# A change to a kernel

A Trainium2 kernel in raw Bass. Each change is traced through the code before it is run; then its result is given, and at the end why.

## The inputs

From the reference program:

~~~python
kernel_name = 'mk_metaformer_d1_conv_nchw384_r4_c982e1'
~~~

The reference program's inputs, by name, type and shape:

~~~text
x: float32 [4, 96, 56, 56]
L0_conv_w_v: float32 [96, 1, 3, 3]
L0_conv_b_v: float32 [96]
L0_conv_w_q: float32 [96, 1, 3, 3]
L0_conv_b_q: float32 [96]
L0_conv_w_k: float32 [96, 1, 3, 3]
L0_conv_b_k: float32 [96]
L0_conv_w_off1: float32 [96, 1, 3, 3]
L0_conv_b_off1: float32 [96]
L0_conv_ln_g: float32 [96]
L0_conv_ln_b: float32 [96]
L0_conv_w_off2: float32 [2, 96]
L0_conv_w_out: float32 [96, 96]
L0_ffn_gate_w: float32 [96, 4]
L0_ffn_gate_b: float32 [4]
L0_ffn_w1: float32 [4, 96, 384]
L0_ffn_b1: float32 [4, 384]
L0_ffn_w2: float32 [4, 384, 96]
L0_ffn_b2: float32 [4, 96]
~~~

## The kernel

This version passes the check below. Parts that the changes do not touch are left out, as marked.

~~~python
import concourse.bass as bass
from concourse import mybir
from contextlib import ExitStack
BATCH, C, H, W = 4, 96, 56, 56
PIX = H * W
HK, WK = H // 2, W // 2
SAMPLES = HK * WK
HEADS, HC = 12, 32
CH_PER_HEAD = C // HEADS
QUARTERS = HC // CH_PER_HEAD
QPIX = PIX // QUARTERS
SCALE = HC ** -0.5
EXPERTS, HID = 4, 4 * C
LN1_EPS, OFF_EPS, LN2_EPS = 1e-6, 1e-5, 1e-5
TP = 112
NT = PIX // TP
GRP = 4
NG = NT // GRP
GPIX = GRP * TP
SP = 98
NS = SAMPLES // SP
YPIX = QPIX // 2
NY = PIX // YPIX
HCH = 128
NCH = EXPERTS * HID // HCH
CPE = HID // HCH
TAPS = 9
PAIRS = PIX // 2
ODD_BASE = PAIRS + 1
TABLE_ROWS = ODD_BASE + PAIRS
ACT_JOBS = ([("xT", g) for g in range(NG)] + [("xc", g) for g in range(NG)]
# ... lines 32 to 36 left out
DVE_JOBS = ([("offs", 0)] + [("kv", g) for g in range(QUARTERS)] + [("y", g) for g in range(NY)]
            + [("score", 0)])
NA, ND = len(ACT_JOBS), len(DVE_JOBS)
DVE_STEPS = 154
CHUNKS = NG * NCH
OUTPUTS = NG * EXPERTS
OUTPUT_EVERY = 4.7
FREE_OUTPUTS = EXPERTS
NORM_DVE = 4
AT = {"xT": 0, "xc": 7, "offT": 14, "keyT": 18, "offc": 20, "offs": 22, "valT": 38,
      "kv": 58, "mix": 58, "y": 59, "x1T": 62, "x1c": 69, "score": 75, "gateT": 80}
def build(nc, t, out):
    f32, f32r, i32 = mybir.dt.float32, mybir.dt.float32r, mybir.dt.int32
    ALU, ACT, AX = mybir.AluOpType, mybir.ActivationFunctionType, mybir.AxisListType
    table = nc.dram_tensor("value_table", (TABLE_ROWS, 2 * C), f32, kind="Internal").ap()
    gates = nc.dram_tensor("gate_rows", (BATCH * NG, EXPERTS * GPIX), f32, kind="Internal").ap()
    with ExitStack() as ctx:
        def sb(name, shape, dt=f32):
            return ctx.enter_context(nc.sbuf_tensor(name, shape, dt))
        def pb(name, shape):
            return ctx.enter_context(nc.psum_tensor(name, shape, f32))
        def sem(name):
            return ctx.enter_context(nc.semaphore(name))
        ident = sb("ident", [128, 128])
        head_mask = sb("head_mask", [C, C])
        ref = sb("ref", [SP, NS, 2])
# ... lines 63 to 75 left out
        xT = sb("xT", [TP, NT, C])
        valT = xT
# ... lines 78 to 80 left out
        val = big[0:C, :].rearrange("c (h w) -> c h w", h=H)
        got = big[0:SP, 0:NS * 4 * C].rearrange("p (n r a c) -> p n r a c", n=NS, r=2, a=2)
        xc = big[0:C, :]
        query = sb("query", [C, H, W])
        key = sb("key", [C, HK, WK])
        keyT = sb("keyT", [SP, NS, C])
        vs = sb("vs", [SP, NS, C])
        off_area = sb("off_area", [128, 2, 2 * SAMPLES])
        off = off_area[0:C, 0, 0:SAMPLES].rearrange("c (h w) -> c h w", h=HK)
        offT = off_area[0:SP, 0, SAMPLES:SAMPLES + NS * C].rearrange("p (n c) -> p n c", n=NS)
        offg = off_area[0:C, 1, 0:SAMPLES]
        kv = off_area[0:C, 0, 0:QUARTERS * QUARTERS * C].rearrange("c (q k d) -> c q k d", q=QUARTERS, k=QUARTERS)
        mix = off_area[0:C, 1, 0:QUARTERS * QUARTERS * C].rearrange("c (q k d) -> c q k d", q=QUARTERS, k=QUARTERS)
# ... lines 94 to 102 left out
        pz = sb("pz", [SP, NS, 2])
# ... lines 104 to 106 left out
        gt = sb("gt", [SP, NS, 2])
# ... lines 108 to 120 left out
        gateT = sb("gateT", [NT * EXPERTS, TP])
        x1 = sb("x1", [C, 2, PIX])
# ... lines 123 to 127 left out
        res = sb("res", [C, 2, GPIX])
        pa = [pb(f"pa{i}", [128, 512]) for i in range(2)]
        pd = [pb(f"pd{i}", [128, 512]) for i in range(2)]
        ph = [pb(f"ph{i}", [128, 512]) for i in range(2)]
        py = [pb(f"py{i}", [128, 512]) for i in range(2)]
# ... lines 133 to 136 left out
        act_done = sem("act_done")
        dve_full = sem("dve_full")
        dve_done = sem("dve_done")
        dve_step = sem("dve_step")
        x_stats = sem("x_stats")
        x_normed = sem("x_normed")
        x_normed_act = sem("x_normed_act")
        pad_zero = sem("pad_zero")
        off_conv = sem("off_conv")
        key_conv = sem("key_conv")
        val_conv = sem("val_conv")
        query_conv = sem("query_conv")
        off_normed = sem("off_normed")
        pos_raw = sem("pos_raw")
        pos_tanh = sem("pos_tanh")
        rows_ready = sem("rows_ready")
        table_out = sem("table_out")
# ... lines 154 to 156 left out
        x1_stats = sem("x1_stats")
        x1_normed = sem("x1_normed")
        x1_normed_act = sem("x1_normed_act")
        x1_kept = sem("x1_kept")
# ... lines 161 to 167 left out
        hid_act = sem("hid_act")
        hid_used = sem("hid_used")
        ye_ready = sem("ye_ready")
        pool_step = sem("pool_step")
        res_ready = sem("res_ready")
        res_out = [sem(f"res_out{i}") for i in range(2)]
        consts = [(ident, "ident"), (head_mask, "head_mask"), (ref, "ref"), (conv_w, "conv_w"),
                  (conv_b, "conv_b"), (ln_gb, "ln_gb"), (woff2, "woff2"), (wout, "wout"),
                  (gate_w, "gate_w"), (b1, "b1"), (b2, "b2"), (w1.rearrange("c (e h) -> c e h", e=EXPERTS), "w1"), (w2, "w2")]
        NCONST = 16 * (len(consts) + 1)
        def aj(name, g=0):
            return ACT_JOBS.index((name, g)) + 1
        def dj(name, g=0):
            return DVE_JOBS.index((name, g)) + 1
        x_rows = t["x"].rearrange("b c h w -> (b c) (h w)")
        out_rows = out.rearrange("b c h w -> (b c) (h w)")
        def wait(eng, semaphore, value):
            if not (isinstance(value, int) and value <= 0):
                eng.wait_ge(semaphore, value)
        def half(b):
            return (b % 2) * PIX
        blk = ctx.enter_context(nc.Block())
        @blk.sync
        def _(sp):
            for dst, name in consts:
                sp.dma_start(dst if name == "w1" else dst[:], t[name]).then_inc(consts_in, 16)
            sp.dma_start(gate_b[:, :], t["gate_b"].to_broadcast([TP, EXPERTS])).then_inc(consts_in, 16)
            sp.wait_ge(pad_zero, 1)
            flat = table.rearrange("r c -> (r c)")
            for start in (PIX * C, TABLE_ROWS * 2 * C - C):
                sp.dma_start(flat[start:start + C].rearrange("(c o) -> c o", o=1), xpad[:, 0, 0:1]).then_inc(table_edge, 16)
            def load_x(b):
                wait(sp, x1_kept, b)
                wait(sp, act_done, (b - 1) * NA + aj("x1T", NG - 1) if b else 0)
                sp.dma_start(x[:, :], x_rows[b * C:(b + 1) * C, :]).then_inc(x_in, 16)
            def store_table(b):
                sp.wait_ge(act_done, b * NA + aj("valT", NG - 1))
                odd = ODD_BASE * 2 * C - C
                for start in (0, odd):
                    sp.dma_start(flat[start:start + PIX * C].rearrange("(p k) -> p k", p=TP),
                                 valT[:, :, :].rearrange("p t c -> p (t c)")).then_inc(table_out, 16)
            def store_gates(b):
                sp.wait_ge(act_done, b * NA + aj("gateT"))
                sp.dma_start(gates[b * NG:(b + 1) * NG, :].rearrange("g (r p) -> (g r) p", p=TP), gateT[:, :]).then_inc(gate_out, 16)
            def load_gates(b, g):
                if g == 0:
                    sp.wait_ge(gate_out, 16 * (b + 1))
                for k in range(2):
                    sp.wait_ge(ye_ready, FREE_OUTPUTS + b * OUTPUTS + EXPERTS * (g - 1) + 2 * k + 2)
                    sp.dma_start(gate_all[:, 2 * k:2 * k + 2, :].rearrange("c e p -> c (e p)"),
                                 gates[b * NG + g:b * NG + g + 1, 2 * k * GPIX:(2 * k + 2) * GPIX].to_broadcast([C, 2 * GPIX])).then_inc(gate_in[k], 16)
            def store_result(b, g):
                sp.wait_ge(res_ready, 1 + b * NG + g + 1)
                sp.dma_start(out_rows[b * C:(b + 1) * C, g * GPIX:(g + 1) * GPIX], res[:, g % 2, :]).then_inc(res_out[g % 2], 16)
            load_x(0)
            store_table(0)
            store_gates(0)
            for b in range(BATCH):
                load_gates(b, 0)
                if b < BATCH - 1:
                    load_x(b + 1)
                for g in range(NG):
                    if g < NG - 1:
                        load_gates(b, g + 1)
                    if g == 3 and b < BATCH - 1:
                        store_table(b + 1)
                    store_result(b, g)
                if b < BATCH - 1:
                    store_gates(b + 1)
            sp.wait_ge(res_out[0], BATCH * 16 * ((NG + 1) // 2))
            sp.wait_ge(res_out[1], BATCH * 16 * (NG // 2))
        @blk.tensor
        def _(pe):
            def act_bank(b, name, g=0):
                j = aj(name, g) - 1
                wait(pe, act_done, b * NA + j - 1)
                return pa[j % 2]
            def dve_bank(b, name, g=0):
                j = dj(name, g) - 1
                wait(pe, dve_done, b * ND + j - 1)
                return pd[j % 2]
            def transposes(bank, ins, size, n):
                for k, piece in enumerate(ins):
                    last = nc.tensor.transpose(bank[0:n, k * size:(k + 1) * size], piece, ident[0:size, 0:size])
                return last
            def channels_back(b, name, normed, normed_act):
                for g in range(NG):
                    if g < NORM_DVE:
                        pe.wait_ge(normed, b * NORM_DVE + g + 1)
                    else:
                        pe.wait_ge(normed_act, b * (NG - NORM_DVE) + g - NORM_DVE + 1)
                    bank = act_bank(b, name, g)
                    transposes(bank, [xT[:, GRP * g + k, :] for k in range(GRP)], TP, C).then_inc(act_full, 1)
            def attention(b, experts_to):
                experts_to(AT["xT"])
                pe.wait_ge(x_in, b * 16 + 16)
# ... lines 264 to 269 left out
                for name, src, ready in (("offT", offf, off_conv), ("keyT", keyf, key_conv)):
                    experts_to(AT[name])
                    pe.wait_ge(ready, b + 1)
                    for g in range(2):
                        bank = act_bank(b, name, g)
                        transposes(bank, [src[:, (4 * g + k) * SP:(4 * g + k + 1) * SP] for k in range(4)], C, SP).then_inc(act_full, 1)
                experts_to(AT["offc"])
                pe.wait_ge(off_normed, b + 1)
                for g in range(2):
                    bank = act_bank(b, "offc", g)
                    transposes(bank, [offT[:, 4 * g + k, :] for k in range(4)], SP, C).then_inc(act_full, 1)
                experts_to(AT["offs"])
                pe.wait_ge(act_done, b * NA + aj("offc", 1))
                bank = dve_bank(b, "offs")
                for k in range(NS):
                    last = nc.tensor.matmul(bank[0:SP, 2 * k:2 * k + 2], offg[:, k * SP:(k + 1) * SP], woff2[:, :], start=True, stop=True)
                last.then_inc(dve_full, 1)
                experts_to(AT["valT"])
                pe.wait_ge(val_conv, b + 1)
                valf = val.rearrange("c h w -> c (h w)").rearrange("c (p t) -> c t p", t=NT)
                for g in range(NG):
# ... lines 291 to 294 left out
                for q in range(QUARTERS):
                    pe.wait_ge(sampled, b * QUARTERS + q + 1)
                    bank = dve_bank(b, "kv", q)
                    for h in range(2):
                        last = nc.tensor.matmul(bank[0:C, 0:QUARTERS * C], vs[:, 2 * q + h, :], keyq[:, h], start=(h == 0), stop=(h == 1))
                    last.then_inc(dve_full, 1)
                experts_to(AT["mix"])
                for q in range(QUARTERS):
                    pe.wait_ge(dve_done, b * ND + dj("kv", q))
                    bank = act_bank(b, "mix", q)
                    for k in range(QUARTERS):
                        last = nc.tensor.matmul(bank[0:C, k * C:(k + 1) * C], kv[:, q, k, :], wout[:, :], start=True, stop=True)
                    last.then_inc(act_full, 1)
                experts_to(AT["y"])
                pe.wait_ge(query_conv, b + 1)
                queryf = query[:, :, :].rearrange("c h w -> c (h w)")
                for n in range(NY):
                    q, h = n // 2, n % 2
                    pe.wait_ge(act_done, b * NA + aj("mix", q))
                    bank = dve_bank(b, "y", n)
                    for k in range(QUARTERS):
                        last = nc.tensor.matmul(bank[0:C, 0:YPIX], mix[:, q, k, :], queryf[:, k * QPIX + h * YPIX:k * QPIX + (h + 1) * YPIX],
                                                start=(k == 0), stop=(k == QUARTERS - 1))
                    last.then_inc(dve_full, 1)
                experts_to(AT["x1T"])
                for g in range(NG):
                    pe.wait_ge(dve_done, b * ND + dj("y", min(NY - 1, ((g + 1) * GPIX - 1) // YPIX)))
                    bank = act_bank(b, "x1T", g)
                    transposes(bank, [x[:, (GRP * g + k) * TP:(GRP * g + k + 1) * TP] for k in range(GRP)], C, TP).then_inc(act_full, 1)
                experts_to(AT["x1c"])
                channels_back(b, "x1c", x1_normed, x1_normed_act)
                experts_to(AT["score"])
                pe.wait_ge(act_done, b * NA + aj("x1c", NG - 1))
                bank = dve_bank(b, "score")
                for k in range(NT):
                    last = nc.tensor.matmul(bank[0:TP, EXPERTS * k:EXPERTS * (k + 1)], xc[:, k * TP:(k + 1) * TP], gate_w[:, :], start=True, stop=True)
                last.then_inc(dve_full, 1)
                experts_to(AT["gateT"])
                pe.wait_ge(gate_ready, b + 1)
                bank = act_bank(b, "gateT")
                transposes(bank, [gate[:, :, :, :].rearrange("p g e s -> p (g e s)")], TP, NT * EXPERTS).then_inc(act_full, 1)
            def experts(b):
                issued = [0]
                def second(k):
                    g, c = k // NCH, k % NCH
                    e, j = c // CPE, c % CPE
                    pe.wait_ge(hid_act, b * CHUNKS + k + 1)
                    if j == 0:
                        pe.wait_ge(ye_ready, FREE_OUTPUTS + b * OUTPUTS + g * EXPERTS + e - 1)
                    nc.tensor.matmul(py[e % 2][0:C, 0:GPIX], w2[:, c, :], hid[:, k % 3, :], start=(j == 0), stop=(j == CPE - 1)).then_inc(hid_used, 1)
                def issue_to(end):
                    while issued[0] < end:
                        k = issued[0]
                        g, c = k // NCH, k % NCH
                        if c == 0:
                            pe.wait_ge(x_split, b * NG + g + 1)
                        if k >= 2:
                            pe.wait_ge(hid_act, b * CHUNKS + k - 1)
                        cols = slice(c * HCH, (c + 1) * HCH)
                        px = bass.ds(half(b) + g * GPIX, GPIX)
                        bank = ph[k % 2][:, 0:GPIX]
                        nc.tensor.matmul(bank, w1_hi[:, cols], xh[:, px], start=True, stop=False)
                        nc.tensor.matmul(bank, w1_hi[:, cols], xl[:, px], start=False, stop=False)
                        nc.tensor.matmul(bank, w1_lo[:, cols], xh[:, px], start=False, stop=True).then_inc(hid_full, 1)
                        if k >= 1:
                            second(k - 1)
                        issued[0] += 1
                        if issued[0] == CHUNKS:
                            second(k)
                return issue_to
# ... lines 365 to 373 left out
        def _(act):
            def empty(b, name, g, dst, n, size, scale=1.0):
                j = aj(name, g) - 1
                act.wait_ge(act_full, b * NA + j + 1)
                src = pa[j % 2][0:n, 0:size]
                if len(dst.shape) == 3:
                    src = src.rearrange("p (a c) -> p a c", a=dst.shape[1])
                nc.scalar.activation(dst, src, ACT.Copy, scale=scale).then_inc(act_done, 1)
            def normalise(b, stats, normed):
                act.wait_ge(stats, b + 1)
                for k in range(NORM_DVE * GRP, NT):
                    last = nc.scalar.activation(xT[:, k, :], xT[:, k, :], ACT.Identity, bias=shift[0:TP, k:k + 1], scale=rstd[0:TP, k:k + 1])
                    if k % GRP == GRP - 1:
                        last.then_inc(normed, 1)
            def attention(b, experts_to):
                experts_to(AT["xT"])
                for g in range(NG):
                    empty(b, "xT", g, xT[:, GRP * g:GRP * (g + 1), :], TP, GRP * C)
                experts_to(AT["xc"])
                normalise(b, x_stats, x_normed_act)
                for g in range(NG):
                    r = g * GPIX // W
                    empty(b, "xc", g, xpad[:, 1 + r:1 + r + GPIX // W, 1:1 + W], C, GPIX)
                experts_to(AT["offT"])
                for g in range(2):
                    empty(b, "offT", g, offT[:, 4 * g:4 * g + 4, :], SP, 4 * C)
                experts_to(AT["keyT"])
                for g in range(2):
                    empty(b, "keyT", g, keyT[:, 4 * g:4 * g + 4, :], SP, 4 * C, scale=SCALE)
                experts_to(AT["offc"])
                for g in range(2):
                    j = aj("offc", g) - 1
                    act.wait_ge(act_full, b * NA + j + 1)
                    nc.scalar.activation(offg[:, g * 4 * SP:(g + 1) * 4 * SP], pa[j % 2][0:C, 0:4 * SP], ACT.Gelu, bias=ln_gb[:, 1:2], scale=ln_gb[:, 0:1]).then_inc(act_done, 1)
                experts_to(AT["valT"])
                for g in range(NG):
                    empty(b, "valT", g, valT[:, GRP * g:GRP * (g + 1), :], TP, GRP * C)
                act.wait_ge(pos_raw, b + 1)
                nc.scalar.activation(pt[:, :, :], pz[:, :, :], ACT.Tanh).then_inc(pos_tanh, 1)
                experts_to(AT["mix"])
                for q in range(QUARTERS):
                    empty(b, "mix", q, mix[:, q, :, :], C, QUARTERS * C)
                experts_to(AT["x1T"])
                for g in range(NG):
                    empty(b, "x1T", g, xT[:, GRP * g:GRP * (g + 1), :], TP, GRP * C)
                experts_to(AT["x1c"])
                normalise(b, x1_stats, x1_normed_act)
                for g in range(NG):
                    empty(b, "x1c", g, xc[:, g * GPIX:(g + 1) * GPIX], C, GPIX)
                experts_to(AT["score"] + 1)
                act.wait_ge(score_ready, b + 1)
                nc.scalar.activation(ex[:, :, :], sc[:, :, :], ACT.Exp).then_inc(score_exp, 1)
                experts_to(AT["gateT"])
                empty(b, "gateT", 0, gateT[:, :], NT * EXPERTS, TP)
            def experts(b):
                done = [0]
                def gelus_to(end):
                    while done[0] < end:
                        k = done[0]
                        act.wait_ge(hid_full, b * CHUNKS + k + 1)
                        nc.scalar.activation(hid[:, k % 3, :], ph[k % 2][:, 0:GPIX], ACT.Gelu, bias=b1[:, k % NCH:k % NCH + 1]).then_inc(hid_act, 1)
                        done[0] += 1
                return gelus_to
            act.wait_ge(pad_zero, 1)
            act.wait_ge(consts_in, NCONST)
            attention(0, lambda n: None)
            with act.Fori(0, BATCH - 1) as b:
# ... lines 441 to 445 left out
        def _(dve):
            v = nc.vector
            n = [0]
            def step(ins):
                n[0] += 1
                ins.then_inc(dve_step, 1)
                return n[0]
            nc.vector.memset(xpad[:], 0.0).then_inc(pad_zero, 1)
            nc.vector.memset(ye[:, :, 0:1], 0.0).then_inc(ye_ready, FREE_OUTPUTS)
            dve.wait_ge(consts_in, NCONST)
            w1f = w1
            v.tensor_copy(w1_hi[:, :], w1f).then_inc(dve_step, 1)
            dve.wait_ge(dve_step, 1)
            v.tensor_tensor(w1_lo[:, :], w1f, w1_hi[:, :].bitcast(f32), ALU.subtract).then_inc(weights_split, 1)
            BASE = 1
            def attention(b, turn):
                def need(count):
                    dve.wait_ge(dve_step, b * DVE_STEPS + BASE + count)
                def link(ins):
                    need(step(ins))
                def statistics(np_, nt, eps):
                    S = lambda k: st[0:np_, 0:nt, k]
                    A = lambda m: m[0:np_, 0:nt]
                    step(v.tensor_tensor(A(sa), S(1), S(4), ALU.add))
                    step(v.tensor_tensor(A(sd), S(1), S(4), ALU.subtract))
                    link(v.tensor_tensor(A(sv), S(2), S(5), ALU.add))
                    step(v.tensor_scalar(A(mean), A(sa), 0.5, None, ALU.mult))
                    step(v.tensor_tensor(A(sd), A(sd), A(sd), ALU.mult))
                    link(v.tensor_scalar(A(sv), A(sv), 1.0 / C, eps, ALU.mult, ALU.add))
                    link(v.scalar_tensor_tensor(A(sv), A(sd), 0.25, A(sv), ALU.mult, ALU.add))
                    link(v.tensor_scalar(A(si), A(sv).bitcast(i32), 1, None, ALU.logical_shift_right))
                    link(v.tensor_scalar(A(rstd).bitcast(i32), A(si), -1.0, float(0x5F3759DF), ALU.mult, ALU.add))
                    for _ in range(3):
                        link(v.scalar_tensor_tensor(A(su), A(sv), -0.5, A(rstd), ALU.mult, ALU.mult))
                        link(v.tensor_tensor(A(su), A(su), A(rstd), ALU.mult))
                        link(v.scalar_tensor_tensor(A(rstd), A(su), 1.5, A(rstd), ALU.add, ALU.mult))
                    turn(1.9)
                def norm_tokens(name, eps, stats, normed):
                    for g in range(NG):
                        dve.wait_ge(act_done, b * NA + aj(name, g))
                        for k in range(GRP * g, GRP * (g + 1)):
                            last = v.bn_stats(st[0:TP, k, :], xT[:, k, :])
                        turn(0.7)
                    link(last)
                    statistics(TP, NT, eps)
                    v.scalar_tensor_tensor(shift[0:TP, :], mean[0:TP, :], -1.0, rstd[0:TP, :], ALU.mult, ALU.mult).then_inc(stats, 1)
                    for k in range(NORM_DVE * GRP):
                        last = v.tensor_scalar(xT[:, k, :], xT[:, k, :], mean[0:TP, k:k + 1], rstd[0:TP, k:k + 1], ALU.subtract, ALU.mult)
                        if k % GRP == GRP - 1:
                            last.then_inc(normed, 1)
                    turn(3.0)
                def conv(i, dst, stride, ready):
                    for tap in range(TAPS):
                        turn(3.3 if stride == 1 else 0.9)
                        dy, dx = tap // 3, tap % 3
                        src = xpad[:, dy:dy + H:stride, dx:dx + W:stride]
                        if tap == 0:
                            link(v.tensor_scalar(dst, src, conv_w[:, i, 0:1], conv_b[:, i:i + 1], ALU.mult, ALU.add))
                        elif tap < TAPS - 1:
                            link(v.scalar_tensor_tensor(dst, src, conv_w[:, i, tap:tap + 1], dst, ALU.mult, ALU.add))
                        else:
                            v.scalar_tensor_tensor(dst, src, conv_w[:, i, tap:tap + 1], dst, ALU.mult, ALU.add).then_inc(ready, 1)
                def floor(dst, src, big, m=1.0):
                    link(v.tensor_scalar(dst, src, m, 8388608.0, ALU.mult, ALU.add))
                    link(v.tensor_scalar(dst, dst, 8388608.0, None, ALU.subtract))
                    link(v.scalar_tensor_tensor(big, src, m, dst, ALU.mult, ALU.is_lt))
                    link(v.tensor_tensor(dst, dst, big, ALU.subtract))
                n[0] = 0
                norm_tokens("xT", LN1_EPS, x_stats, x_normed)
                dve.wait_ge(act_done, b * NA + aj("xc", NG - 1))
                conv(0, off, 2, off_conv)
                conv(1, key[:, :, :], 2, key_conv)
                for g in range(2):
                    dve.wait_ge(act_done, b * NA + aj("offT", g))
                    for k in range(4 * g, 4 * g + 4):
                        last = v.bn_stats(st[0:SP, k, :], offT[:, k, :])
                link(last)
                statistics(SP, NS, OFF_EPS)
                for k in range(NS):
                    last = v.tensor_scalar(offT[:, k, :], offT[:, k, :], mean[0:SP, k:k + 1], rstd[0:SP, k:k + 1], ALU.subtract, ALU.mult)
                last.then_inc(off_normed, 1)
                conv(2, val, 1, val_conv)
                dve.wait_ge(dve_full, b * ND + dj("offs"))
                v.tensor_tensor(pz[:, :, :], pd[0][0:SP, 0:2 * NS].rearrange("p (n k) -> p n k", k=2), ref[:, :, :], ALU.add).then_inc(dve_done, 1)
                dve.wait_ge(dve_done, b * ND + dj("offs"))
                v.tensor_copy(gt[:, :, :], pz[:, :, :]).then_inc(pos_raw, 1)
                dve.wait_ge(pos_tanh, b + 1)
                link(v.tensor_scalar(pos[:, :, :], pt[:, :, :], 1.0, 0.5 * (W - 1), ALU.add, ALU.mult))
                floor(fl[:, :, :], pos[:, :, :], gt[:, :, :])
                link(v.tensor_scalar(fl[:, :, :], fl[:, :, :], float(W - 2), None, ALU.min))
                step(v.tensor_tensor(wf[:, :, :], pos[:, :, :], fl[:, :, :], ALU.subtract))
                floor(hx[:, :], fl[:, :, 1], hg[:, :], 0.5)
# ... lines 538 to 540 left out
                v.tensor_copy(rows[:, 0, :], ix[:, :])
                v.tensor_scalar(rows[:, 1, :], ix[:, :], float(W // 2), None, ALU.add).then_inc(rows_ready, 1)
                link(v.tensor_scalar(wi[:, :, :], wf[:, :, :], -1.0, 1.0, ALU.mult, ALU.add))
                for r, a in enumerate((wi, wf)):
                    for c, d in enumerate((wi, wf)):
                        last = v.tensor_tensor(w4[:, :, r, c], a[:, :, 0], d[:, :, 1], ALU.mult)
                link(last)
                conv(3, query[:, :, :], 1, query_conv)
                dve.wait_ge(gathered, (b + 1) * 16 * 2 * NS)
                counts = {}
                for r in range(2):
                    for c in range(2):
                        for k in range(NS):
                            w = w4[:, k, r, c:c + 1]
                            if r == c == 0:
# ... lines 556 to 561 left out
                            elif k % 2:
                                ins.then_inc(sampled, 1)
                turn(6.0)
                for q in range(QUARTERS):
                    dve.wait_ge(dve_full, b * ND + dj("kv", q))
                    v.tensor_tensor(kv[:, q, :, :], pd[(dj("kv", q) - 1) % 2][0:C, 0:QUARTERS * C].rearrange("c (k d) -> c k d", d=C),
                                    head_mask[:, :].rearrange("c (o d) -> c o d", o=1).to_broadcast([C, QUARTERS, C]), ALU.mult).then_inc(dve_done, 1)
                for m in range(NY):
                    dve.wait_ge(dve_full, b * ND + dj("y", m))
                    px = slice(m * YPIX, (m + 1) * YPIX)
                    v.tensor_tensor(x[:, px], pd[(dj("y", m) - 1) % 2][0:C, 0:YPIX], x[:, px], ALU.add).then_inc(dve_done, 1)
                norm_tokens("x1T", LN2_EPS, x1_stats, x1_normed)
                for g in range(NG):
                    dve.wait_ge(act_done, b * NA + aj("x1c", g))
                    px = slice(g * GPIX, (g + 1) * GPIX)
                    to = bass.ds(half(b) + g * GPIX, GPIX)
                    link(v.tensor_copy(xh[:, to], xc[:, px]))
                    v.tensor_tensor(xl[:, to], xc[:, px], xh[:, to].bitcast(f32), ALU.subtract).then_inc(x_split, 1)
                    turn(0.9)
                turn(2.0)
                dve.wait_ge(dve_full, b * ND + dj("score"))
                full = lambda m: m[:, :].rearrange("p (t o) -> p t o", o=1).to_broadcast([TP, NT, EXPERTS])
                v.tensor_tensor(sc[:, :, :], pd[(dj("score") - 1) % 2][0:TP, 0:NT * EXPERTS].rearrange("p (t e) -> p t e", e=EXPERTS),
                                gate_b[:, :].rearrange("p (o e) -> p o e", o=1).to_broadcast([TP, NT, EXPERTS]), ALU.add).then_inc(dve_done, 1)
                dve.wait_ge(dve_done, b * ND + dj("score"))
                link(v.tensor_reduce(mx[:, :], sc[:, :, :], AX.X, ALU.max))
                v.tensor_tensor(sc[:, :, :], sc[:, :, :], full(mx), ALU.subtract).then_inc(score_ready, 1)
                dve.wait_ge(score_exp, b + 1)
                link(v.tensor_reduce(mx[:, :], ex[:, :, :], AX.X, ALU.add))
                link(v.reciprocal(mx[:, :], mx[:, :]))
# ... lines 592 to 600 left out
                link(v.scalar_tensor_tensor(ex[:, :, :], rank[:, :, :], 1.5, ex[:, :, :], ALU.is_lt, ALU.mult))
                link(v.tensor_reduce(mx[:, :], ex[:, :, :], AX.X, ALU.add))
                link(v.tensor_scalar(mx[:, :], mx[:, :], 1e-9, None, ALU.add))
                link(v.reciprocal(mx[:, :], mx[:, :]))
                v.tensor_tensor(gate[:, :, :, :].rearrange("p g e s -> p g s e"), ex[:, :, :].rearrange("p (g s) e -> p g s e", s=GRP),
                                mx[:, :].rearrange("p (g s o) -> p g s o", s=GRP, o=1).to_broadcast([TP, NG, GRP, EXPERTS]), ALU.mult).then_inc(gate_ready, 1)
                assert n[0] == DVE_STEPS, n[0]
            def experts(b):
                done = [0]
                def outputs_to(end):
                    while done[0] < end:
                        g, e = done[0] // EXPERTS, done[0] % EXPERTS
                        dve.wait_ge(hid_used, b * CHUNKS + (done[0] + 1) * CPE)
                        if e % 2 == 0:
                            dve.wait_ge(gate_in[e // 2], 16 * (b * NG + g + 1))
                        if e == 0:
                            dve.wait_ge(res_ready, 1 + b * NG + g)
                        v.scalar_tensor_tensor(ye[:, e, :], py[e % 2][0:C, 0:GPIX], b2[:, e:e + 1], gate_all[:, e, :], ALU.add, ALU.mult).then_inc(ye_ready, 1)
                        done[0] += 1
                return outputs_to
            def beside(outputs_to):
                spent = [0.0]
                def turn(us):
                    spent[0] += us
                    outputs_to(min(OUTPUTS, int(spent[0] / OUTPUT_EVERY)))
                return turn
            attention(0, lambda us: None)
            with dve.Fori(0, BATCH - 1) as b:
                outputs_to = experts(b)
                attention(b + 1, beside(outputs_to))
                outputs_to(OUTPUTS)
            experts(BATCH - 1)(OUTPUTS)
        @blk.gpsimd
        def _(pool):
            p = nc.gpsimd
            steps = [0]
            def gather(b):
                pool.wait_ge(rows_ready, b + 1)
                pool.wait_ge(table_out, 32 * (b + 1))
                for k in range(NS):
                    for r in range(2):
                        p.indirect_dma_start(got[:, k, r, :, :].rearrange("p a c -> p (a c)"), None, table,
                                             bass.IndirectOffsetOnAxis(ap=rows[:, r, k:k + 1], axis=0)).then_inc(gathered, 16)
            def keep_x1(b):
                pool.wait_ge(dve_done, b * ND + dj("y", NY - 1))
                p.tensor_copy(x1[:, b % 2, :], x[:, :]).then_inc(x1_kept, 1)
            def sum_group(b, g):
                i = b * NG + g
                per = (NG + 1) // 2 if g % 2 == 0 else NG // 2
                wait(pool, res_out[g % 2], 16 * (b * per + g // 2))
                if g == 0:
                    pool.wait_ge(x1_kept, b + 1)
                r = res[:, g % 2, :]
                for e in range(EXPERTS):
                    pool.wait_ge(ye_ready, FREE_OUTPUTS + i * EXPERTS + e + 1)
                    ins = p.tensor_tensor(r, x1[:, b % 2, g * GPIX:(g + 1) * GPIX] if e == 0 else r, ye[:, e, :], ALU.add)
                    if e < EXPERTS - 1:
                        steps[0] += 1
                        ins.then_inc(pool_step, 1)
                        pool.wait_ge(pool_step, steps[0])
                    else:
                        ins.then_inc(res_ready, 1)
            p.memset(res[:, :, 0:1], 0.0).then_inc(res_ready, 1)
            pool.wait_ge(table_edge, 32)
            gather(0)
            keep_x1(0)
            for b in range(BATCH):
                for g in range(NG):
                    sum_group(b, g)
                    if g == 2 and b < BATCH - 1:
                        gather(b + 1)
                    if g == 4 and b < BATCH - 1:
                        keep_x1(b + 1)
def kernel(**inputs):
    import numpy as np
    import concourse.bacc as bacc
    from concourse.bass_utils import run_bass_kernel_spmd as run
    f = np.float32
    a = {k: np.asarray(v) for k, v in inputs.items()}
    conv = [("off1"), ("k"), ("v"), ("q")]
    n = np.arange(SAMPLES).reshape(NS, SP).T
    ref = np.stack([(n // WK + 0.5).astype(f) / f(HK) * f(2) - f(1), (n % WK + 0.5).astype(f) / f(WK) * f(2) - f(1)], axis=-1)
    ch = np.arange(C) // CH_PER_HEAD
    arrays = {
        "x": a["x"],
        "ident": np.eye(128, dtype=f),
        "head_mask": (ch[:, None] == ch[None, :]).astype(f),
        "ref": ref.astype(f),
        "conv_w": np.stack([a[f"L0_conv_w_{k}"].reshape(C, TAPS) for k in conv], axis=1),
        "conv_b": np.stack([a[f"L0_conv_b_{k}"] for k in conv], axis=1),
        "ln_gb": np.stack([a["L0_conv_ln_g"], a["L0_conv_ln_b"]], axis=1),
        "woff2": a["L0_conv_w_off2"].T,
        "wout": a["L0_conv_w_out"].T,
        "gate_w": a["L0_ffn_gate_w"],
        "gate_b": a["L0_ffn_gate_b"].reshape(1, EXPERTS),
        "w1": a["L0_ffn_w1"].transpose(1, 0, 2),
        "b1": a["L0_ffn_b1"].reshape(NCH, HCH).T,
        "w2": a["L0_ffn_w2"].reshape(NCH, HCH, C).transpose(1, 0, 2),
        "b2": a["L0_ffn_b2"].T,
    }
    arrays = {"in_" + k: np.ascontiguousarray(v) for k, v in arrays.items()}
    nc = bacc.Bacc("TRN2", target_bir_lowering=False, num_devices=1)
    t = {k[3:]: nc.dram_tensor(k, v.shape, mybir.dt.from_np(v.dtype), kind="ExternalInput").ap() for k, v in arrays.items()}
    out = nc.dram_tensor("out", (BATCH, C, H, W), mybir.dt.float32, kind="ExternalOutput").ap()
    build(nc, t, out)
    r = run(nc, [arrays], core_ids=[0])
    return r.results[0]["out"]
~~~

## The check

Each version is built for the chip and then run in the instruction-level simulator with its race detector on. The run must end, and the outputs must be finite and agree with the reference within bounds. A version can fail by a data race, a semaphore race, a deadlock, NaN or inf, wrong values, a read of memory that it has not written, or a refusal by the build. The simulator fills memory that was never written with NaN and refuses most reads of bytes that still belong to an earlier tile.

## Change 1, to the kernel above

~~~diff
--- before.py
+++ after.py
@@ -40,11 +40,12 @@
 DVE_STEPS = 154
 CHUNKS = NG * NCH
 OUTPUTS = NG * EXPERTS
-OUTPUT_EVERY = 4.7
+OUTPUT_EVERY = 4.2
+OUTPUT_LAG = 6.0
 FREE_OUTPUTS = EXPERTS
 NORM_DVE = 4
-AT = {"xT": 0, "xc": 7, "offT": 14, "keyT": 18, "offc": 20, "offs": 22, "valT": 38,
-      "kv": 58, "mix": 58, "y": 59, "x1T": 62, "x1c": 69, "score": 75, "gateT": 80}
+AT = {"xT": 0, "xc": 7, "offT": 13, "keyT": 19, "offc": 22, "offs": 24, "tanh": 32, "valT": 46,
+      "kv": 74, "mix": 74, "y": 75, "x1T": 77, "x1c": 80, "score": 83, "gateT": 84}
 def build(nc, t, out):
     f32, f32r, i32 = mybir.dt.float32, mybir.dt.float32r, mybir.dt.int32
     ALU, ACT, AX = mybir.AluOpType, mybir.ActivationFunctionType, mybir.AxisListType
@@ -168,8 +169,7 @@
         hid_act = sem("hid_act")
         hid_used = sem("hid_used")
         ye_ready = sem("ye_ready")
-        pool_step = sem("pool_step")
-        res_ready = sem("res_ready")
+        ye_summed = sem("ye_summed")
         res_out = [sem(f"res_out{i}") for i in range(2)]
         consts = [(ident, "ident"), (head_mask, "head_mask"), (ref, "ref"), (conv_w, "conv_w"),
                   (conv_b, "conv_b"), (ln_gb, "ln_gb"), (woff2, "woff2"), (wout, "wout"),
@@ -179,6 +179,7 @@
             return ACT_JOBS.index((name, g)) + 1
         def dj(name, g=0):
             return DVE_JOBS.index((name, g)) + 1
+        flat = table.rearrange("r c -> (r c)")
         x_rows = t["x"].rearrange("b c h w -> (b c) (h w)")
         out_rows = out.rearrange("b c h w -> (b c) (h w)")
         def wait(eng, semaphore, value):
@@ -193,19 +194,15 @@
                 sp.dma_start(dst if name == "w1" else dst[:], t[name]).then_inc(consts_in, 16)
             sp.dma_start(gate_b[:, :], t["gate_b"].to_broadcast([TP, EXPERTS])).then_inc(consts_in, 16)
             sp.wait_ge(pad_zero, 1)
-            flat = table.rearrange("r c -> (r c)")
             for start in (PIX * C, TABLE_ROWS * 2 * C - C):
                 sp.dma_start(flat[start:start + C].rearrange("(c o) -> c o", o=1), xpad[:, 0, 0:1]).then_inc(table_edge, 16)
             def load_x(b):
-                wait(sp, x1_kept, b)
+                wait(sp, x1_kept, 16 * b)
                 wait(sp, act_done, (b - 1) * NA + aj("x1T", NG - 1) if b else 0)
                 sp.dma_start(x[:, :], x_rows[b * C:(b + 1) * C, :]).then_inc(x_in, 16)
-            def store_table(b):
-                sp.wait_ge(act_done, b * NA + aj("valT", NG - 1))
-                odd = ODD_BASE * 2 * C - C
-                for start in (0, odd):
-                    sp.dma_start(flat[start:start + PIX * C].rearrange("(p k) -> p k", p=TP),
-                                 valT[:, :, :].rearrange("p t c -> p (t c)")).then_inc(table_out, 16)
+            def keep_x1(b):
+                sp.wait_ge(dve_done, b * ND + dj("y", NY - 1))
+                sp.dma_start(x1[:, b % 2, :], x[:, :]).then_inc(x1_kept, 16)
             def store_gates(b):
                 sp.wait_ge(act_done, b * NA + aj("gateT"))
                 sp.dma_start(gates[b * NG:(b + 1) * NG, :].rearrange("g (r p) -> (g r) p", p=TP), gateT[:, :]).then_inc(gate_out, 16)
@@ -217,21 +214,22 @@
                     sp.dma_start(gate_all[:, 2 * k:2 * k + 2, :].rearrange("c e p -> c (e p)"),
                                  gates[b * NG + g:b * NG + g + 1, 2 * k * GPIX:(2 * k + 2) * GPIX].to_broadcast([C, 2 * GPIX])).then_inc(gate_in[k], 16)
             def store_result(b, g):
-                sp.wait_ge(res_ready, 1 + b * NG + g + 1)
+                sp.wait_ge(ye_summed, EXPERTS + b * OUTPUTS + EXPERTS * (g + 1))
                 sp.dma_start(out_rows[b * C:(b + 1) * C, g * GPIX:(g + 1) * GPIX], res[:, g % 2, :]).then_inc(res_out[g % 2], 16)
             load_x(0)
-            store_table(0)
+            keep_x1(0)
+            load_x(1)
             store_gates(0)
             for b in range(BATCH):
                 load_gates(b, 0)
-                if b < BATCH - 1:
-                    load_x(b + 1)
                 for g in range(NG):
                     if g < NG - 1:
                         load_gates(b, g + 1)
-                    if g == 3 and b < BATCH - 1:
-                        store_table(b + 1)
                     store_result(b, g)
+                if b < BATCH - 1:
+                    keep_x1(b + 1)
+                if b < BATCH - 2:
+                    load_x(b + 2)
                 if b < BATCH - 1:
                     store_gates(b + 1)
             sp.wait_ge(res_out[0], BATCH * 16 * ((NG + 1) // 2))
@@ -405,11 +403,16 @@
                     j = aj("offc", g) - 1
                     act.wait_ge(act_full, b * NA + j + 1)
                     nc.scalar.activation(offg[:, g * 4 * SP:(g + 1) * 4 * SP], pa[j % 2][0:C, 0:4 * SP], ACT.Gelu, bias=ln_gb[:, 1:2], scale=ln_gb[:, 0:1]).then_inc(act_done, 1)
-                experts_to(AT["valT"])
-                for g in range(NG):
-                    empty(b, "valT", g, valT[:, GRP * g:GRP * (g + 1), :], TP, GRP * C)
+                experts_to(AT["tanh"])
                 act.wait_ge(pos_raw, b + 1)
                 nc.scalar.activation(pt[:, :, :], pz[:, :, :], ACT.Tanh).then_inc(pos_tanh, 1)
+                experts_to(AT["valT"])
+                for g in range(NG):
+                    empty(b, "valT", g, valT[:, GRP * g:GRP * (g + 1), :], TP, GRP * C)
+                act.wait_ge(act_done, b * NA + aj("valT", NG - 1))
+                for start in (0, ODD_BASE * 2 * C - C):
+                    act.dma_start(flat[start:start + PIX * C].rearrange("(p k) -> p k", p=TP),
+                                  valT[:, :, :].rearrange("p t c -> p (t c)")).then_inc(table_out, 16)
                 experts_to(AT["mix"])
                 for q in range(QUARTERS):
                     empty(b, "mix", q, mix[:, q, :, :], C, QUARTERS * C)
@@ -494,9 +497,11 @@
                         if k % GRP == GRP - 1:
                             last.then_inc(normed, 1)
                     turn(3.0)
-                def conv(i, dst, stride, ready):
+                def conv(i, dst, stride, ready, amid=None):
                     for tap in range(TAPS):
                         turn(3.3 if stride == 1 else 0.9)
+                        if tap == 3 and amid:
+                            amid()
                         dy, dx = tap // 3, tap % 3
                         src = xpad[:, dy:dy + H:stride, dx:dx + W:stride]
                         if tap == 0:
@@ -524,11 +529,12 @@
                 for k in range(NS):
                     last = v.tensor_scalar(offT[:, k, :], offT[:, k, :], mean[0:SP, k:k + 1], rstd[0:SP, k:k + 1], ALU.subtract, ALU.mult)
                 last.then_inc(off_normed, 1)
-                conv(2, val, 1, val_conv)
-                dve.wait_ge(dve_full, b * ND + dj("offs"))
-                v.tensor_tensor(pz[:, :, :], pd[0][0:SP, 0:2 * NS].rearrange("p (n k) -> p n k", k=2), ref[:, :, :], ALU.add).then_inc(dve_done, 1)
-                dve.wait_ge(dve_done, b * ND + dj("offs"))
-                v.tensor_copy(gt[:, :, :], pz[:, :, :]).then_inc(pos_raw, 1)
+                def raw_positions():
+                    dve.wait_ge(dve_full, b * ND + dj("offs"))
+                    v.tensor_tensor(pz[:, :, :], pd[0][0:SP, 0:2 * NS].rearrange("p (n k) -> p n k", k=2), ref[:, :, :], ALU.add).then_inc(dve_done, 1)
+                    dve.wait_ge(dve_done, b * ND + dj("offs"))
+                    v.tensor_copy(gt[:, :, :], pz[:, :, :]).then_inc(pos_raw, 1)
+                conv(2, val, 1, val_conv, amid=raw_positions)
                 dve.wait_ge(pos_tanh, b + 1)
                 link(v.tensor_scalar(pos[:, :, :], pt[:, :, :], 1.0, 0.5 * (W - 1), ALU.add, ALU.mult))
                 floor(fl[:, :, :], pos[:, :, :], gt[:, :, :])
@@ -613,8 +619,7 @@
                         dve.wait_ge(hid_used, b * CHUNKS + (done[0] + 1) * CPE)
                         if e % 2 == 0:
                             dve.wait_ge(gate_in[e // 2], 16 * (b * NG + g + 1))
-                        if e == 0:
-                            dve.wait_ge(res_ready, 1 + b * NG + g)
+                        dve.wait_ge(ye_summed, b * OUTPUTS + done[0] + 1)
                         v.scalar_tensor_tensor(ye[:, e, :], py[e % 2][0:C, 0:GPIX], b2[:, e:e + 1], gate_all[:, e, :], ALU.add, ALU.mult).then_inc(ye_ready, 1)
                         done[0] += 1
                 return outputs_to
@@ -622,7 +627,7 @@
                 spent = [0.0]
                 def turn(us):
                     spent[0] += us
-                    outputs_to(min(OUTPUTS, int(spent[0] / OUTPUT_EVERY)))
+                    outputs_to(max(0, min(OUTPUTS, int((spent[0] - OUTPUT_LAG) / OUTPUT_EVERY))))
                 return turn
             attention(0, lambda us: None)
             with dve.Fori(0, BATCH - 1) as b:
@@ -633,7 +638,6 @@
         @blk.gpsimd
         def _(pool):
             p = nc.gpsimd
-            steps = [0]
             def gather(b):
                 pool.wait_ge(rows_ready, b + 1)
                 pool.wait_ge(table_out, 32 * (b + 1))
@@ -641,36 +645,26 @@
                     for r in range(2):
                         p.indirect_dma_start(got[:, k, r, :, :].rearrange("p a c -> p (a c)"), None, table,
                                              bass.IndirectOffsetOnAxis(ap=rows[:, r, k:k + 1], axis=0)).then_inc(gathered, 16)
-            def keep_x1(b):
-                pool.wait_ge(dve_done, b * ND + dj("y", NY - 1))
-                p.tensor_copy(x1[:, b % 2, :], x[:, :]).then_inc(x1_kept, 1)
             def sum_group(b, g):
                 i = b * NG + g
                 per = (NG + 1) // 2 if g % 2 == 0 else NG // 2
                 wait(pool, res_out[g % 2], 16 * (b * per + g // 2))
                 if g == 0:
-                    pool.wait_ge(x1_kept, b + 1)
+                    pool.wait_ge(x1_kept, 16 * (b + 1))
                 r = res[:, g % 2, :]
                 for e in range(EXPERTS):
                     pool.wait_ge(ye_ready, FREE_OUTPUTS + i * EXPERTS + e + 1)
                     ins = p.tensor_tensor(r, x1[:, b % 2, g * GPIX:(g + 1) * GPIX] if e == 0 else r, ye[:, e, :], ALU.add)
-                    if e < EXPERTS - 1:
-                        steps[0] += 1
-                        ins.then_inc(pool_step, 1)
-                        pool.wait_ge(pool_step, steps[0])
-                    else:
-                        ins.then_inc(res_ready, 1)
-            p.memset(res[:, :, 0:1], 0.0).then_inc(res_ready, 1)
+                    ins.then_inc(ye_summed, 1)
+                    pool.wait_ge(ye_summed, EXPERTS + i * EXPERTS + e + 1)
+            p.memset(res[:, :, 0:1], 0.0).then_inc(ye_summed, EXPERTS)
             pool.wait_ge(table_edge, 32)
             gather(0)
-            keep_x1(0)
             for b in range(BATCH):
                 for g in range(NG):
                     sum_group(b, g)
-                    if g == 2 and b < BATCH - 1:
+                    if g == 3 and b < BATCH - 1:
                         gather(b + 1)
-                    if g == 4 and b < BATCH - 1:
-                        keep_x1(b + 1)
 def kernel(**inputs):
     import numpy as np
     import concourse.bacc as bacc
~~~

### Trace

1. The diff in order.
   - Constants: `OUTPUT_EVERY` 4.7 to 4.2, `OUTPUT_LAG = 6.0` is new, and the `AT` thresholds rise (valT 38 to 46, kv 58 to 74, x1T 62 to 77, x1c 69 to 80, score 75 to 83, gateT 80 to 84).
   - Semaphores: `pool_step` and `res_ready` give way to `ye_summed`.
   - `flat` moves to the outer scope.
   - SP: `store_table` goes, `keep_x1` becomes a DMA from x to x1, and `load_x`, `store_result` and the order of the queue change.
   - ACT: Tanh moves before valT, and two table DMAs are added on `table_out`.
   - DVE: `raw_positions` runs inside conv 2 at tap 3. Outputs wait on `ye_summed`. The turn formula subtracts the lag.
   - Pool: sums count `ye_summed`, gather moves to g == 3, and its `keep_x1` goes.

2. Sizes: NT = 28, NG = 7, HID = 384, CPE = 3, NCH = 12, CHUNKS = 84, OUTPUTS = 28.

3. `ye_summed`: the memset adds 4. Output 0 of batch 0 waits for 1, which the memset gives. Output k waits for k+1, and the sum of output k-4 brings the count to 4+(k-4)+1 = k+1. For batch 1, output 0 waits for 29, which is the sum of output 24. Slot reuse in `ye` is ordered. `store_result(b, g)` waits for 4+28b+4(g+1), the last sum of that group. Every increment comes from Pool, which waits for each one. The memset of `res` precedes the first sum through `ye_summed`, the DVE output and `ye_ready`.

4. x and x1: `keep_x1(b)` waits for the last y add. `load_x(b+1)` waits for x1_kept 16(b+1) and for the last x1T emptying, so the DMA read and the PE reads end before x is overwritten. Keep b+1 needs a y that depends on x_in b+1, so two keeps are never in flight together. x1 half (b+1)%2 was last read by the sums of b-1, and SP has waited for those results. No race here.

5. Table DMAs on ACT: they wait for valT 6, and SP or ACT may issue a plain DMA (HWDGE). Could x1T overwrite `valT` (= xT) too soon? Gather waits for `table_out` 32(b+1), DVE waits for `gathered`, and kv, mix, y and x1T follow from that. Closed by the gather wait. The full count of 32 covers both DMAs.

6. `raw_positions`: pd[0] holds offs. `dve_done` still counts offs first, and `gt` is copied after the wait on `pz`. Before tap 3 the turns sum to 27.9+13.2 = 41.1, giving int(35.1/4.2) = 8 outputs, which needs hid_used 24. PE passes 24 chunks (23 seconds), issues offs, then runs on into the valT threshold, where second(23) comes. ACT runs gelus to 32 before it waits for `pos_raw`, so it can supply this. No cycle here.

7. Does gather at g == 3 starve DVE? It needs 16 outputs before DVE waits for `gathered`. Turns: norm 4.9+1.9+3.0 = 9.8, convs 0 and 1 16.2, offset statistics 1.9, convs 2 and 3 59.4, in all 87.3. int(81.3/4.2) = 19, at least 16. Output 18 needs the sum of 14, made before the gather. This closes.

8. Now the PE thresholds against DVE's outputs. `issue_to(end)` issues the last first-stage chunk end-1 and runs `second(end-2)`. In it, `if j == 0: pe.wait_ge(ye_ready, FREE_OUTPUTS + b * OUTPUTS + g * EXPERTS + e - 1)`, so for output number o = k/3 it requires o-1 outputs to be written.
   - offT 13: second(9) needs 2 outputs. Conv 0 ends at 17.9, so int(11.9/4.2) = 2. Enough.
   - keyT 19: second(15) needs 4. Conv 1 ends at 26.0, giving 4. Enough.
   - offc 22: second(18) needs 5. At 27.9 there are 5. Enough.
   - offs 24: second(21) needs 6. By tap 1 of conv 2, at 34.5, there are 6. Enough.
   - valT 46: second(42) needs 13. Conv 2 ends with 12, but DVE goes on: PE's stall does not block Tanh, and tap 0 of conv 3 (60.9) gives int(54.9/4.2) = 13. Enough.

9. kv 74: PE runs second(72), g = 6, e = 0, j = 0, and waits for ye_ready 4+24-1 = 27 in batch 0, meaning 23 outputs. What can DVE have written? Before its kv loop the printed turns end with `turn(6.0)`: 93.3 in all, int(87.3/4.2) = int(20.78) = 20. DVE then executes `dve.wait_ge(dve_full, b * ND + dj("kv", q))`, and no output follows until kv is met. The kv matmul stands behind PE's in-order queue, which waits for outputs 20 to 22. PE waits for DVE and DVE waits for PE.

10. Could unprinted lines alter this? Lines 291 to 294, 538 to 540 and 556 to 561 are left out. The `experts_to(AT["kv"])` call is in none of the printed lines, and a further `turn` could be hidden. Even if the kv threshold were not applied there, `experts_to(AT["mix"])` is printed with 74, and `experts_to(AT["x1T"])` with 77. At mix, PE has issued the four kv products as DVE frees banks, yet DVE next waits for y, which needs mix: the same 20 against 23. The old constants fit the printed turns: mix 58 needed 17 outputs against int(93.3/4.7) = 19, x1T 62 needed 19 against 19, and score 75 needed 23 against int(111.4/4.7) = 23.

11. The later thresholds fall short as well. x1T 77 requires second(75), hence 24 outputs against 20. Score 83 requires second(81), hence 26, while the turns reach 111.4 and int(105.4/4.2) = 25.

12. The `ye_summed`, x1, table and tanh moves close by their waits. The fault is the schedule: in the first loop trip, PE stands at second(72) with ye_ready at most 24 against 27, and DVE stands at a `dve_full` wait. It depends on no timing, only on fixed program order. The forecast is a hang, with the hidden lines as the one reservation.

Verdict before the run: it deadlocks (chance of passing: 9 in 100).

### Result

The version deadlocked.

~~~text
DeadlockException: Deadlock detected!
simulate(): machine quiescent with 18 timeline(s) still parked — deadlock:
  Core 0: DVE waits for PE, PE waits for DVE.
  The program has branches, so an instruction said to be still to come may never run.
  Core 0: DVE is stuck at I-4613 (TensorTensor, kernel.py:573): dve_full (Sem105) is 15 and must be >= 16. PE I-1069 (Matmult, kernel.py:283) adds 1 on each pass of its loop, and PE is stuck in that loop at I-1558; 13 more instructions would add to it.
  Core 0: PE is stuck at I-1558 (Matmult, kernel.py:342): ye_ready (Sem138) is 24 and must be >= 25. DVE I-4046 (TensorScalarPtr, kernel.py:623) adds 1 on each pass of its loop, and DVE is stuck 
~~~

## Trying a fix

Step 9 found it: `dve_full` 15 below 16 is kv 0 of batch 1. `ye_ready` 24 means 20 outputs; 25 belongs to `second(66)`, before step 9's `second(72)`. Lower kv, mix, y, x1T, score, plus unlisted x1c 80: 25 outputs against 23. Thresholds keep the new pacing.

~~~diff
--- before.py
+++ after.py
@@ -46,5 +46,5 @@
 NORM_DVE = 4
 AT = {"xT": 0, "xc": 7, "offT": 13, "keyT": 19, "offc": 22, "offs": 24, "tanh": 32, "valT": 46,
-      "kv": 74, "mix": 74, "y": 75, "x1T": 77, "x1c": 80, "score": 83, "gateT": 84}
+      "kv": 64, "mix": 64, "y": 65, "x1T": 66, "x1c": 73, "score": 79, "gateT": 84}
 def build(nc, t, out):
     f32, f32r, i32 = mybir.dt.float32, mybir.dt.float32r, mybir.dt.int32
~~~

PE now needs 19 outputs at kv and mix and 20 at y and x1T, where DVE has 20; 22 at x1c against 23; 24 at score against 25. In reverse, DVE's 20, 22 and 25 outputs need `hid_used` 60, 66 and 75, and PE supplies 63, 72 and 78. At gateT, DVE waits for nothing from PE's transpose and finishes the outputs. The risk is a race in the moved DMAs or an effect of the left-out lines. Chance of passing: 86 in 100.

The patched version passed the check.

The run confirms that the thresholds as lowered end the deadlock without a race or a wrong value (the patched version was not run on a chip). The patch cures the fault and keeps the new pacing and the moved work. It gives up part of the rise: fewer expert chunks stand before kv to score, and more are left for gateT. The x1T, x1c and score values were not tested alone. No further place needs mending.

## Why change 1 failed

The rule comes from the code: PE and DVE each run in program order, so at every wait of DVE on PE, the outputs DVE has already made must cover those that PE's chunks ask for before the awaited product. The old `AT` and `OUTPUT_EVERY` kept that balance. A chip would hang too (not run); the Trainium skill's page "Debugging Trainium Hangs" names unsatisfiable semaphore waits as a cause.

The trace in hindsight. Step 9 decided it, by setting 20 outputs against the kv threshold. Its stopping point is wrong: "PE runs second(72)" is not reached, since PE stops first at `second(66)`. Step 12 repeats it: "at most 24 against 27" should be 24 against 25. The message settles the doubt of step 10, since `ye_ready` 24 means no left-out turn added an output, and `dve_full` 15 means that PE stopped in the chunks before the first kv product. Step 1 says that the `AT` thresholds rise, but offT falls from 14 to 13, and xT and xc stay; this has no part in the deadlock. Step 11 leaves out x1c 80. Its shortfalls at x1T and score, and the one at x1c, were not run; the patched version lowers all three thresholds.

To carry over. When a change moves the chunk thresholds of one engine or the pacing of another, compare at every cross-engine wait how many outputs are made with how many the partner's chunks need, and take the first chunk that falls short rather than the last.
